# A change to a kernel

A Trainium2 kernel in raw Bass. Each change is traced through the code before it is run; then its result is given, and at the end why.

## The inputs

From the reference program:

~~~python
kernel_name = 'mk_pixart_seq_d4_seqx_r8_1f26ae'
~~~

The reference program's inputs, by name, type and shape:

~~~text
x: float32 [4, 256, 128]
cond_1024: float32 [4, 128]
ctx_1024: float32 [4, 1601, 128]
L0_xcond_ln_gamma: float32 [128]
L0_xcond_ln_beta: float32 [128]
L0_xcond_Wq: float32 [128, 128]
L0_xcond_Wk: float32 [128, 128]
L0_xcond_Wv: float32 [128, 128]
L0_xcond_router_W: float32 [384, 3]
L0_xcond_router_b: float32 [3]
L0_xcond_e_w1: float32 [3, 384, 256]
L0_xcond_e_b1: float32 [3, 256]
L0_xcond_e_w2: float32 [3, 256, 128]
L0_xcond_e_b2: float32 [3, 128]
L0_xcond_gate_w1: float32 [384, 128]
L0_xcond_gate_b1: float32 [128]
L0_xcond_gate_w2: float32 [128, 128]
L0_xcond_gate_b2: float32 [128]
L0_xcond_out_w: float32 [128, 128]
L0_xcond_out_b: float32 [128]
L1_xcond_ln1_g: float32 [128]
L1_xcond_ln1_b: float32 [128]
L1_xcond_aff1_w: float32 [128, 256]
L1_xcond_aff1_b: float32 [256]
L1_xcond_ln2_g: float32 [128]
L1_xcond_ln2_b: float32 [128]
L1_xcond_aff2_w: float32 [128, 256]
L1_xcond_aff2_b: float32 [256]
L1_xcond_sa_qw: float32 [128, 128]
L1_xcond_sa_qb: float32 [128]
L1_xcond_sa_kw: float32 [128, 128]
L1_xcond_sa_kb: float32 [128]
L1_xcond_sa_vw: float32 [128, 128]
L1_xcond_sa_vb: float32 [128]
L1_xcond_sa_ow: float32 [128, 128]
L1_xcond_sa_ob: float32 [128]
L1_xcond_ca_qw: float32 [128, 128]
L1_xcond_ca_qb: float32 [128]
L1_xcond_ca_kw: float32 [128, 128]
L1_xcond_ca_kb: float32 [128]
L1_xcond_ca_vw: float32 [128, 128]
L1_xcond_ca_vb: float32 [128]
L1_xcond_ca_ow: float32 [128, 128]
L1_xcond_ca_ob: float32 [128]
L1_xcond_ffn_w1: float32 [128, 512]
L1_xcond_ffn_b1: float32 [512]
L1_xcond_ffn_w2: float32 [512, 128]
L1_xcond_ffn_b2: float32 [128]
L2_xcond_ln1_w: float32 [256, 128]
L2_xcond_ln1_b: float32 [256]
L2_xcond_ln2_w: float32 [256, 128]
L2_xcond_ln2_b: float32 [256]
L2_xcond_ln3_w: float32 [256, 128]
L2_xcond_ln3_b: float32 [256]
L2_xcond_qkv_w: float32 [384, 128]
L2_xcond_sa_out_w: float32 [128, 128]
L2_xcond_q_w: float32 [128, 128]
L2_xcond_k_w: float32 [128, 128]
L2_xcond_v_w: float32 [128, 128]
L2_xcond_ca_out_w: float32 [128, 128]
L2_xcond_ffn_w1: float32 [512, 128]
L2_xcond_ffn_b1: float32 [512]
L2_xcond_ffn_w2: float32 [128, 512]
L2_xcond_ffn_b2: float32 [128]
L3_xcond_w_ada: float32 [128, 1152]
L3_xcond_b_ada: float32 [1152]
L3_xcond_w_qkv: float32 [128, 384]
L3_xcond_b_qkv: float32 [384]
L3_xcond_w_so: float32 [128, 128]
L3_xcond_b_so: float32 [128]
L3_xcond_w_q: float32 [128, 128]
L3_xcond_b_q: float32 [128]
L3_xcond_w_kv: float32 [128, 256]
L3_xcond_b_kv: float32 [256]
L3_xcond_w_co: float32 [128, 128]
L3_xcond_b_co: float32 [128]
L3_xcond_w_m1: float32 [128, 1024]
L3_xcond_b_m1: float32 [1024]
L3_xcond_w_m2: float32 [512, 128]
L3_xcond_b_m2: float32 [128]
~~~

## The kernel

This version passes the check below. Parts that the changes do not touch are left out, as marked.

~~~python
import numpy as np
import concourse.bass as bass
from concourse import mybir
F32 = mybir.dt.float32
BF16 = mybir.dt.bfloat16
ALU = mybir.AluOpType
ACT = mybir.ActivationFunctionType
AX = mybir.AxisListType
P = 128
D = 128
HEADS, HD = 16, 8
GROUP = 4
GROUPS = HEADS // GROUP
BATCHES, TOK, CTX = 4, 256, 1601
PAIR = 2
N = PAIR * TOK
CTX_TILES = -(-CTX // P)
SHIFT, WIN = 32, 64
TOPK = 16
# ... lines 20 to 24 left out
SCALE = float(np.float32(1.0) / np.sqrt(np.float32(HD)))
LOW = -3.0e38
BY_DIM = np.array([(h, d) for d in range(HD) for h in range(HEADS)])
BY_GROUP = np.array([(GROUP * g + j, d) for g in range(GROUPS) for d in range(HD) for j in range(GROUP)])
# ... lines 29 to 65 left out
class SemaphoreSet:
    def __init__(self, nc, name, n):
        self.sems = [nc.alloc_semaphore(f"{name}{i}") for i in range(n)]
        self.range = range(self.sems[0].num, self.sems[0].num + n)
        self.used = 0
    def take(self, n=1):
        got = self.sems[self.used:self.used + n]
        self.used += n
        return got[0] if n == 1 else got
def build_program(nc, x_in, ctx_in, cond_in, weights_in, modw_in, bias_in, const_in, rope_in, out, last_stage=99):
# ... lines 76 to 80 left out
    ident = sb("ident", [P, P])
# ... lines 82 to 88 left out
    tmp_a = sb("tmp_a", [P, N])
# ... lines 90 to 96 left out
    k_room = sb("k_room", [P, 3 * GROUP * CTX], BF16)
    values = sb("values", [P, PAIR * CTX_TILES, VROW])
    attn_tok = sb("attn_tok", [P, PAIR, 2, D])
    attn = sb("attn", [P, N])
    heads_out = sb("heads_out", [P, TOK])
# ... lines 102 to 104 left out
    neg_parts = sb("neg_parts", [P, 2, 2, 3, GROUP], BF16)
    neg_rows = [sb(f"neg_rows{i}", [24, P], BF16) for i in range(2)]
    sums_inv = sb("sums_inv", [P, 2, GROUP])
    shared = sb("shared", [P, 9920])
    slots = [k_room[:, i * GROUP * CTX:(i + 1) * GROUP * CTX] for i in range(3)]
    slots.append(shared[:, 9920 - GROUP * CTX // 2:9920].bitcast(BF16))
    k_stack = [v.rearrange("p (j n) -> p j n", j=GROUP) for v in slots]
    k_tokens = k_room[:, 0:HEADS * N].rearrange("p (h n) -> p h n", h=HEADS)
    def part(first, shape):
        size = int(np.prod(shape))
        v = shared[:, first:first + size]
# ... lines 116 to 127 left out
    probs = [part(1024 * i, [GROUP, TOK]) for i in range(4)]
# ... lines 129 to 131 left out
    v0 = part(PAIR * CTX, [PAIR * CTX_TILES, D])
    probs0 = [part(PAIR * CTX + PAIR * CTX_TILES * D + TOK * i, [TOK]) for i in range(3)]
    neg_row0 = shared[0:1, 7424:7424 + N]
    untaken = [part(CTX * i, [CTX]) for i in range(2)]
    weight_e = [part(CTX * (2 + i), [CTX]) for i in range(2)]
    probs_t = [part(4 * CTX + CTX_TILES * P * i, [CTX_TILES, P]) for i in range(2)]
    best = sb("best", [P, 2, TOPK + 1])
    ps = nc.alloc_psum_tensor("ps", [P, 8, 512], F32)
# ... lines 140 to 142 left out
    def bias(name, i=0):
# ... lines 144 to 155 left out
    def tile_rows(t):
        return min(P, CTX - t * P)
    def load_constants():
        s, other = semaphores()
        loaded, cond_loaded, filled, silu_done, mod_ready, biased, step = [s.take() for _ in range(7)]
        with nc.Block() as block:
            @block.sync
            def _(sp):
# ... lines 164 to 167 left out
                sp.dma_start(ident[:, :], const_in[:, 0:P]).then_inc(loaded, 16)
# ... lines 169 to 182 left out
            def _(dve):
# ... lines 184 to 186 left out
                dve.tensor_copy(ident16[:, :], ident[:, :])
# ... lines 188 to 211 left out
    def load_pair(pair):
        s, other = semaphores()
        loaded, copied, made = s.take(), s.take(), s.take()
        with nc.Block() as block:
# ... lines 216 to 223 left out
            def _(dve):
# ... lines 225 to 228 left out
                for i, name in enumerate(("1aff1", "1aff2")):
                    for b in range(PAIR):
                        dve.tensor_scalar(lnw[:, i, b, 0:1], modc(name, b, 0), bias(f"1g{i + 1}"), None, ALU.mult)
                        dve.scalar_tensor_tensor(lnw[:, i, b, 1:2], modc(name, b, 0), bias(f"1b{i + 1}"),
# ... lines 233 to 255 left out
    def layer_norm(eps, affine):
# ... lines 257 to 259 left out
        with nc.Block() as block:
# ... lines 261 to 269 left out
            def _(act):
                act.wait_ge(centred, 1)
                act.activation(tmp_b[:, :], tmp_a[:, :], ACT.Square).then_inc(squared, 1)
                act.wait_ge(var_ready, 1)
                act.wait_ge(mean_ready, 1)
                act.activation(tmp_b[:, :], var, ACT.Sqrt, bias=eps_col[eps]).then_inc(root_done, 1)
            @block.vector
            def _(dve):
                dve.wait_ge(mean_ready, 1)
                dve.tensor_tensor(tmp_a[:, :], x[:, :], mean, ALU.subtract).then_inc(centred, 1)
# ... lines 280 to 283 left out
                dve.tensor_tensor(tmp_a[:, :], tmp_a[:, :], tmp_b[:, :], ALU.mult).then_inc(scaled, 1)
                dve.wait_ge(scaled, 1)
                for b in range(PAIR):
                    scale, shift = affine(b)
                    dve.tensor_scalar(normed[:, b * TOK:(b + 1) * TOK], tmp_a[:, b * TOK:(b + 1) * TOK],
                                      scale, shift, ALU.mult, ALU.add).then_inc(done, 1)
    def dense(jobs):
        s, other = semaphores()
        product_ready, emptied = s.take(), s.take()
        with nc.Block() as block:
# ... lines 294 to 297 left out
            def _(pe):
                for i, (terms, dst, func, b) in enumerate(jobs):
                    if i >= 4:
                        pe.wait_ge(emptied, i - 3)
                    for k, (lhs, rhs) in enumerate(terms):
# ... lines 303 to 305 left out
            def _(act):
                for i, (terms, dst, func, b) in enumerate(jobs):
                    act.wait_ge(product_ready, i + 1)
                    act.activation(dst, ps[:, i % 4, 0:dst.shape[1]], func, bias=b).then_inc(emptied, 1)
    def add_to_x(terms, b_col, gate=None):
        s, other = semaphores()
        product_ready, gated, added = s.take(), s.take(), s.take()
        with nc.Block() as block:
# ... lines 314 to 317 left out
            def _(pe):
                for k, (lhs, rhs) in enumerate(terms):
# ... lines 320 to 322 left out
            def _(dve):
# ... lines 324 to 331 left out
                for b in range(PAIR):
                    cols = slice(b * TOK, (b + 1) * TOK)
                    dve.tensor_scalar(tmp_a[:, cols], ps[:, 0, cols], b_col, gate(b), ALU.add, ALU.mult) \
                        .then_inc(gated, 1)
                dve.wait_ge(gated, PAIR)
                dve.tensor_tensor(x[:, :], tmp_a[:, :], x[:, :], ALU.add).then_inc(added, 1)
    def project_heads(split_jobs, value_jobs, w_v, rope=False, load_rope=False, fourth_slot=False):
        s, other = semaphores()
        (proj_ready, exact_done, hi_done, rest_done, mid_done, lo_done, turned, rotated, v_ready, v_done,
         rope_loaded, filled) = [s.take() for _ in range(12)]
        with nc.Block() as block:
# ... lines 343 to 354 left out
            def _(pe):
                v_next = 0
                def value_group(i):
                    if i >= 2:
                        pe.wait_ge(v_done, i - 1)
                    for k, (src, tile) in enumerate(value_jobs[i]):
                        mm = pe.matmul(ps[0:src.shape[1], 4 + i % 2, k * D:(k + 1) * D], src, w_v, start=True, stop=True)
                    mm.then_inc(v_ready, 1)
                for c, (src, wk, wr, b, cos, sin, dst) in enumerate(split_jobs):
# ... lines 364 to 380 left out
            def _(act):
                v_next = 0
                def value_group(i):
                    act.wait_ge(v_ready, i + 1)
                    jobs = value_jobs[i]
                    rows, tile = jobs[0][0].shape[1], jobs[0][1]
                    dst = values[0:rows, tile:tile + len(jobs), 0:HEADS * VH] \
                        .rearrange("p t (h c) -> p t h c", c=VH)[:, :, :, 0:HD]
                    src = ps[0:rows, 4 + i % 2, 0:len(jobs) * D].rearrange("p (t h d) -> p t h d", t=len(jobs), d=HD)
                    for k in range(len(jobs)):
                        mm = act.copy(dst[:, k], src[:, k])
                    mm.then_inc(v_done, 1)
                for c, (src, wk, wr, b, cos, sin, dst) in enumerate(split_jobs):
                    n = src.shape[1]
                    if rope:
                        act.wait_ge(rotated, c + 1)
                        act.copy(dst[:, 0, :], split_f[:, c % 2, 0:n]).then_inc(hi_done, 1)
                    else:
                        act.wait_ge(proj_ready, c + 1)
                        if c >= 2:
                            act.wait_ge(rest_done, c - 1)
                        act.activation(split_f[:, c % 2, 0:n], ps[:, c % 2, 0:n], ACT.Identity, bias=b) \
                            .then_inc(exact_done, 1)
                        act.activation(dst[:, 0, :], ps[:, c % 2, 0:n], ACT.Identity, bias=b).then_inc(exact_done, 1)
# ... lines 405 to 411 left out
            def _(dve):
                if load_rope:
                    dve.wait_ge(rope_loaded, 16)
                for c, (src, wk, wr, b, cos, sin, dst) in enumerate(split_jobs):
# ... lines 416 to 426 left out
                    dve.tensor_tensor(rest, exact, dst[:, 0, :], ALU.subtract).then_inc(rest_done, 1)
                    dve.wait_ge(rest_done, c + 1)
# ... lines 429 to 442 left out
    def load_keys(sp, u, ring, terms, copies):
        b, g, slot = u // GROUPS, u % GROUPS, u % ring
        for i in range(3):
            sp.dma_start(k_stack[slot][8 * i:8 * i + 8, :, :],
                         k_parts[32 * g:32 * g + 32, i, b * CTX:(b + 1) * CTX]).then_inc(terms[slot], 16)
        sp.wait_ge(terms[slot], 48 * (u // ring + 1))
        for j in (1, 2):
            sp.dma_start(k_stack[slot][24 * j:24 * j + 24, :, :], k_stack[slot][0:24, :, :]) \
                .then_inc(copies[slot], 16)
    HALF = (CTX + 1) // 2
    def attention(kind, v_bias):
        s, other = semaphores()
        cross = kind == "cross"
        tiles = CTX_TILES if cross else 2
        units = PAIR * GROUPS
        steps = units * tiles
# ... lines 459 to 461 left out
        (st_ready, exp_done, pv_done, a_ready, max_done, small, neg_ready, neg_turned, rows_ready,
         o_copied, o_turned, normalised, all_turned, inverted, cleared) = [s.take() for _ in range(15)]
        chunks = {"cross": 16, "self": 2, "window": 1}[kind]
        smalls = 4 if cross else 3
        keys_of = tile_rows if cross else (lambda t: P)
        a_at = [round(chunks * t / tiles) for t in range(tiles + 1)]
        def key(rows, u, j, at, n):
            b, g = u // GROUPS, u % GROUPS
            if cross:
                return k_stack[u % 4][0:rows, j, at:at + n]
            return k_tokens[0:rows, 4 * g + j, b * TOK + at:b * TOK + at + n]
        def query(rows, u, j, at, n):
            b, g = u // GROUPS, u % GROUPS
            return q_stack[0:rows, 4 * g + j, b * TOK + at:b * TOK + at + n]
        with nc.Block() as block:
            @block.sync
            def _(sp):
                sp.sem_clear(other)
                def rows_out(u):
                    b, g = u // GROUPS, u % GROUPS
                    sp.wait_ge(rows_ready, u + 1)
                    for qt in range(2):
                        sp.dma_start(q_stack[96:99, 4 * g:4 * g + 4, b * TOK + qt * P:b * TOK + (qt + 1) * P],
                                     neg_rows[u % 2][12 * qt:12 * qt + 12, :]).then_inc(neg_loaded[u % 2], 16)
                if cross:
# ... lines 487 to 491 left out
                    for u in range(1, units):
                        rows_out(u)
                        if u + 3 < units:
                            sp.wait_ge(st_ready, 2 * tiles * u)
                            load_keys(sp, u + 3, 4, k_terms, k_copies)
                else:
                    load_token_keys(sp, k_terms[0], q_loaded)
                    for u in range(units):
                        rows_out(u)
            @block.tensor
            def _(pe):
                def phase_a(u, c):
# ... lines 504 to 509 left out
                    if cross:
                        r, half = c // 2, c % 2
                        j, qt = r // 2, r % 2
                        for col in range(0, HALF - half, 512):
                            width = min(512, HALF - half - col)
                            mm = pe.matmul(ps[:, bank + col // 512, 0:width], query(SCORE_ROWS, u, j, qt * P, P),
                                           key(SCORE_ROWS, u, j, half * HALF + col, width), start=True, stop=True)
                    elif kind == "self":
                        for i in range(4):
                            j, qt = (4 * c + i) // 2, i % 2
                            mm = pe.matmul(ps[:, bank + i // 2, (i % 2) * TOK:(i % 2 + 1) * TOK],
                                           query(SCORE_ROWS, u, j, qt * P, P), key(SCORE_ROWS, u, j, 0, TOK),
                                           start=True, stop=True)
                    else:
                        for r in range(8):
                            j, qt = r // 2, r % 2
                            for h in range(2):
                                at = qt * P + h * WIN
# ... lines 528 to 538 left out
                def scores_t(n):
# ... lines 540 to 542 left out
                    rows = keys_of(t)
                    for hp in range(2):
                        if n >= 1:
                            pe.wait_ge(exp_done, 2 * n - 1 + hp)
                        for i in range(2):
# ... lines 548 to 554 left out
                            else:
                                mm = pe.matmul(ps[0:rows, 4 + hp, i * TOK:(i + 1) * TOK],
                                               key(MAX_ROWS, u, j, t * P, rows), query(MAX_ROWS, u, j, 0, TOK),
                                               start=True, stop=True)
                        mm.then_inc(st_ready, 1)
                def weighted(n):
                    u, t = n // tiles, n % tiles
                    b, g = u // GROUPS, u % GROUPS
                    rows = keys_of(t)
                    pe.wait_ge(exp_done, 2 * (n + 1))
                    if t == 0 and u >= 1:
                        pe.wait_ge(normalised, u)
                    for j in range(4):
                        lhs = values[0:rows, b * tiles + t, (4 * g + j) * VH:(4 * g + j) * VH + 32]
                        if kind == "window":
                            mm = pe.matmul(ps[32 * j:32 * j + 32, 6, t * P:(t + 1) * P], lhs,
                                           probs[n % 4][:, j, 0:P], start=True, stop=True)
                        else:
                            mm = pe.matmul(ps[32 * j:32 * j + 32, 6, 0:TOK], lhs, probs[n % 4][0:rows, j, :],
                                           start=(t == 0), stop=(t == tiles - 1))
                    mm.then_inc(pv_done, 1)
                def turn_heads(u):
                    pe.wait_ge(o_copied, u + 1)
                    for qt in range(2):
                        mm = pe.transpose(ps[:, 6, TOK + qt * P:TOK + (qt + 1) * P], heads_out[:, qt * P:(qt + 1) * P],
                                          ident[:, :])
                    mm.then_inc(o_turned, 1)
# ... lines 582 to 584 left out
                for u in range(2 if cross else units):
# ... lines 586 to 589 left out
                if not cross:
                    turn_maxima(units - 1)
                for n in range(steps + 2):
# ... lines 593 to 595 left out
                    if n > tiles and n % tiles == 2 % tiles:
                        turn_heads((n - 2) // tiles - 1)
                    if cross and n < steps:
                        if u + 2 < units:
                            for c in range(a_at[t], a_at[t + 1]):
                                phase_a(u + 2, c)
                        if t == 1 and u + 1 < units:
                            turn_maxima(u + 1)
                    if n >= 2:
                        weighted(n - 2)
                turn_heads(units - 1)
                pe.wait_ge(normalised, units)
                for i in range(2 * PAIR):
                    mm = pe.transpose(ps[:, 0, i * P:(i + 1) * P], attn_tok[:, i // 2, i % 2, :], ident[:, :])
                mm.then_inc(all_turned, 1)
            @block.vector
            def _(dve):
# ... lines 613 to 642 left out
                    dve.wait_ge(small, k + 1)
                    dve.scalar_tensor_tensor(rest, m, -1.0, parts[:, :, 0, :], ALU.mult, ALU.subtract) \
                        .then_inc(small, 1)
                    dve.wait_ge(small, k + 2)
                    dve.tensor_copy(parts[:, :, 1, :], rest).then_inc(small, 1)
                    dve.wait_ge(small, k + 3)
                    dve.tensor_tensor(parts[:, :, 2, :], rest, parts[:, :, 1, :], ALU.subtract).then_inc(neg_ready, 1)
                def heads_to_tokens(u):
                    b, g = u // GROUPS, u % GROUPS
                    dve.wait_ge(o_turned, u + 1)
                    got = ps[:, 6, TOK:2 * TOK].rearrange("p (t j c) -> p t j c", t=2, j=GROUP)
                    dve.reciprocal(sums_inv[:, :, :], got[:, :, :, HD]).then_inc(inverted, 1)
                    dve.wait_ge(inverted, u + 1)
                    dst = attn_tok[:, b, :, 32 * g:32 * g + 32].rearrange("p t (j d) -> p t j d", j=GROUP)
                    inv = sums_inv[:, :, :].unsqueeze(3).to_broadcast([P, 2, GROUP, HD])
                    dve.tensor_tensor(dst, got[:, :, :, 0:HD], inv, ALU.mult).then_inc(normalised, 1)
                if kind == "window":
                    for i in range(4):
                        dve.memset(probs[i][:, :, 0:P], 0.0).then_inc(cleared, 1)
                if cross:
                    maxima_of(0)
                    maxima_of(1)
                    for u in range(units):
                        if u + 2 < units:
                            maxima_of(u + 2, u - 1 if u >= 1 else None)
                        elif u >= 1:
                            heads_to_tokens(u - 1)
                    heads_to_tokens(units - 1)
                else:
                    for u in range(units):
                        maxima_of(u)
                    for u in range(units):
                        heads_to_tokens(u)
            @block.scalar
            def _(act):
                def rows_of_maxima(u):
                    act.wait_ge(neg_turned, u + 1)
                    if u >= 2:
                        act.wait_ge(neg_loaded[u % 2], 32 * (u // 2))
                    act.copy(neg_rows[u % 2][:, :], ps[0:24, 7, 0:P // 2].bitcast(BF16)).then_inc(rows_ready, 1)
                def copy_heads(u):
                    act.wait_ge(pv_done, (u + 1) * tiles)
                    if u >= 1:
                        act.wait_ge(o_turned, u)
                    act.copy(heads_out[:, :], ps[:, 6, 0:TOK]).then_inc(o_copied, 1)
                if kind == "window":
                    act.wait_ge(cleared, 4)
                for u in range(1 if cross else units):
                    rows_of_maxima(u)
                for n in range(steps):
                    u, t = n // tiles, n % tiles
                    rows = keys_of(t)
                    if n >= 4:
                        act.wait_ge(pv_done, n - 3)
                    for hp in range(2):
                        act.wait_ge(st_ready, 2 * n + hp + 1)
                        if kind == "window":
                            for h in range(2):
                                half = slice(h * WIN, (h + 1) * WIN)
                                src = ps[half, 4 + hp, 0:2 * WIN].rearrange("p (j q) -> p j q", j=2)
                                e = act.activation(probs[n % 4][half, 2 * hp:2 * hp + 2, half], src,
                                                   ACT.Exp, scale=SCALE)
                        else:
                            src = ps[0:rows, 4 + hp, :].rearrange("p (j q) -> p j q", j=2)
                            e = act.activation(probs[n % 4][0:rows, 2 * hp:2 * hp + 2, :], src,
                                               ACT.Exp, scale=SCALE)
                        e.then_inc(exp_done, 1)
                    if t == 1 and u >= 1:
                        copy_heads(u - 1)
                    if cross and t == 1 and u + 1 < units:
                        rows_of_maxima(u + 1)
                copy_heads(units - 1)
                act.wait_ge(all_turned, 1)
                b_ap = 0.0 if v_bias is None else v_bias
                act.activation(attn[:, :], ps[:, 0, :], ACT.Identity, bias=b_ap).then_inc(o_copied, 1)
    def top_attention(v_bias):
        s, other = semaphores()
        q_loaded = s.take()
        k_terms, k_copies = s.take(3), s.take(3)
        (s_ready, top8, taken8, top16, taken16, e_done, rest_done, weight_done, t_ready, t_copied,
# ... lines 723 to 730 stand in the diff
            def _(sp):
                sp.sem_clear(other)
                load_keys(sp, 0, 3, k_terms, k_copies)
                load_queries(sp, q_loaded)
                for u in range(1, units):
                    if u >= 3:
                        sp.wait_ge(s_ready, 8 * (u - 2))
                    load_keys(sp, u, 3, k_terms, k_copies)
            @block.tensor
            def _(pe):
                def score_tile(i):
                    u, r = i // 8, i % 8
                    b, g, slot, j, qt = u // GROUPS, u % GROUPS, u % 3, r // 2, r % 2
                    if r == 0:
                        pe.wait_ge(k_copies[slot], 32 * (u // 3 + 1))
                    if i >= 1:
                        pe.wait_ge(e_done, i)
                    for col in range(0, CTX, 512):
                        width = min(512, CTX - col)
                        mm = pe.matmul(ps[:, col // 512, 0:width],
                                       q_stack[0:SCORE_ROWS, 4 * g + j, b * TOK + qt * P:b * TOK + (qt + 1) * P],
                                       k_stack[slot][0:SCORE_ROWS, j, col:col + width], start=True, stop=True)
# ... lines 753 to 774 stand in the diff
                        mm = pe.matmul(ps[32 * j:32 * j + 32, 6, qt * P:(qt + 1) * P],
                                       values[0:rows, b * CTX_TILES + t, h * VH:h * VH + 32],
                                       probs_t[i % 2][0:rows, t, :], start=(t == 0), stop=(t == CTX_TILES - 1))
                    mm.then_inc(pv_done, 1)
# ... lines 779 to 797 stand in the diff
                mm.then_inc(all_turned, 1)
            @block.vector
            def _(dve):
# ... lines 801 to 807 stand in the diff
                    inv = sums_inv[:, :, :].unsqueeze(3).to_broadcast([P, 2, GROUP, HD])
                    dve.tensor_tensor(dst, got[:, :, :, 0:HD], inv, ALU.mult).then_inc(normalised, 1)
                for i in range(total):
                    top, left = best[:, i % 2, :], untaken[i % 2]
                    dve.wait_ge(s_ready, i + 1)
                    if i >= 2:
                        dve.wait_ge(e_done, i - 1)
                        dve.wait_ge(rest_done, i - 1)
                    dve.max(top[:, 0:8], scores).then_inc(top8, 1)
                    if i >= 2:
                        dve.wait_ge(weight_done, i - 1)
                    dve.wait_ge(top8, i + 1)
                    dve.tensor_scalar(top[:, TOPK:TOPK + 1], top[:, 0:1], -SCALE, None, ALU.mult)
                    dve.match_replace(left, top[:, 0:8], scores, LOW).then_inc(taken8, 1)
                    dve.wait_ge(taken8, i + 1)
# ... lines 823 to 843 stand in the diff
                        act.wait_ge(o_turned, u)
                    act.copy(heads_out[:, :], ps[:, 6, 0:TOK]).then_inc(o_copied, 1)
                for i in range(total + 1):
                    if i < total:
# ... lines 848 to 865 stand in the diff
            def _(pool):
                for i in range(total):
                    pool.wait_ge(rest_done, i + 1)
                    pool.wait_ge(e_done, i + 1)
                    pool.tensor_tensor(weight_e[i % 2], weight_e[i % 2], untaken[i % 2], ALU.subtract) \
                        .then_inc(weight_done, 1)
    def project_prototypes():
        jobs = [([(w("0q"), normed[:, :])], tmp_a[:, :])]
        flat = ctx[:, :, :].rearrange("p b n -> p (b n)")
        k_flat = k0.rearrange("p b n -> p (b n)")
        for c in range(0, PAIR * CTX, 512):
            n = min(512, PAIR * CTX - c)
            jobs.append(([(w("0k"), flat[:, c:c + n])], k_flat[:, c:c + n]))
        for b in range(PAIR):
            for t in range(CTX_TILES):
                rows = tile_rows(t)
                jobs.append(([(ctx[:, b, t * P:t * P + rows], w("0v"))], v0[0:rows, b * CTX_TILES + t, :]))
        s, other = semaphores()
        product_ready, act_emptied, dve_emptied = s.take(), s.take(), s.take()
        with nc.Block() as block:
            @block.sync
            def _(sp):
                sp.sem_clear(other)
            @block.tensor
            def _(pe):
                for i, (terms, dst) in enumerate(jobs):
                    if i >= 4:
                        pe.wait_ge(act_emptied if i % 2 == 0 else dve_emptied, (i - 4) // 2 + 1)
                    lhs, rhs = terms[0]
                    pe.matmul(ps[0:dst.shape[0], i % 4, 0:dst.shape[1]], lhs, rhs, start=True, stop=True) \
                        .then_inc(product_ready, 1)
            @block.scalar
            def _(act):
                for i, (terms, dst) in enumerate(jobs):
                    if i % 2 == 0:
                        act.wait_ge(product_ready, i + 1)
                        act.copy(dst, ps[0:dst.shape[0], i % 4, 0:dst.shape[1]]).then_inc(act_emptied, 1)
            @block.vector
            def _(dve):
                for i, (terms, dst) in enumerate(jobs):
                    if i % 2 == 1:
                        dve.wait_ge(product_ready, i + 1)
                        dve.tensor_copy(dst, ps[0:dst.shape[0], i % 4, 0:dst.shape[1]]).then_inc(dve_emptied, 1)
    def prototype_attention():
        s, other = semaphores()
        (a_ready, max_done, neg_ready, neg_turned, row_ready, st_ready, exp_done, pv_done, batch_done, inverted,
         scaled) = [s.take() for _ in range(11)]
        scale0 = float(D) ** -0.5
        tiles = CTX_TILES
        with nc.Block() as block:
            @block.sync
            def _(sp):
                sp.sem_clear(other)
            @block.tensor
            def _(pe):
                for b in range(PAIR):
                    for r in range(4):
                        n = b * 4 + r
                        qt, half = r // 2, r % 2
                        bank = 2 * (n % 2)
                        if n >= 2:
                            pe.wait_ge(max_done, n - 1)
                        for col in range(0, HALF - half, 512):
                            width = min(512, HALF - half - col)
                            mm = pe.matmul(ps[:, bank + col // 512, 0:width],
                                           tmp_a[:, b * TOK + qt * P:b * TOK + (qt + 1) * P],
                                           k0[:, b, half * HALF + col:half * HALF + col + width], start=True, stop=True)
                        mm.then_inc(a_ready, 1)
                pe.wait_ge(neg_ready, 1)
                for i in range(4):
                    mm = pe.transpose(ps[0:1, 4, i * P:(i + 1) * P], max8[:, i:i + 1], ident[:, :])
                mm.then_inc(neg_turned, 1)
                pe.wait_ge(row_ready, 1)
                for n in range(PAIR * tiles + 1):
                    if n < PAIR * tiles:
                        b, t = n // tiles, n % tiles
                        rows = tile_rows(t)
                        if n >= 2:
                            pe.wait_ge(exp_done, n - 1)
                        st = ps[0:rows, n % 2, 0:TOK]
                        pe.matmul(st, k0[:, b, t * P:t * P + rows], tmp_a[:, b * TOK:(b + 1) * TOK],
                                  start=True, stop=False)
                        pe.matmul(st, ones[0:1, 0:rows], neg_row0[:, b * TOK:(b + 1) * TOK],
                                  start=False, stop=True).then_inc(st_ready, 1)
                    if n >= 1:
                        m = n - 1
                        b, t = m // tiles, m % tiles
                        rows = tile_rows(t)
                        pe.wait_ge(exp_done, n)
                        pe.matmul(ps[:, 4 + 2 * b, 0:TOK], v0[0:rows, m, :], probs0[m % 3][0:rows, :],
                                  start=(t == 0), stop=(t == tiles - 1))
                        pe.matmul(ps[:, 5 + 2 * b, 0:TOK], ones[0:rows, :], probs0[m % 3][0:rows, :],
                                  start=(t == 0), stop=(t == tiles - 1)).then_inc(pv_done, 1)
            @block.vector
            def _(dve):
# ... lines 961 to 972 left out
                for b in range(PAIR):
                    cols = slice(b * TOK, (b + 1) * TOK)
                    dve.wait_ge(pv_done, (b + 1) * tiles)
# ... lines 976 to 980 left out
            def _(act):
                for n in range(PAIR * tiles):
                    rows = tile_rows(n % tiles)
                    act.wait_ge(st_ready, n + 1)
                    if n >= 3:
                        act.wait_ge(pv_done, n - 2)
                    act.activation(probs0[n % 3][0:rows, :], ps[0:rows, n % 2, 0:TOK], ACT.Exp, scale=scale0) \
                        .then_inc(exp_done, 1)
    def route():
# ... lines 990 to 992 left out
        with nc.Block() as block:
# ... lines 994 to 1004 left out
            def _(dve):
# ... lines 1006 to 1012 left out
                dve.tensor_tensor(tmp_a[:, :], router_p[:, 0, :], router_p[:, 1, :], ALU.max).then_inc(step, 1)
                dve.wait_ge(step, 1)
                dve.tensor_tensor(tmp_a[:, :], tmp_a[:, :], router_p[:, 2, :], ALU.max).then_inc(step, 1)
                dve.wait_ge(step, 2)
                for e in range(3):
                    dve.tensor_tensor(router_p[:, e, :], router_p[:, e, :], tmp_a[:, :], ALU.subtract).then_inc(step, 1)
# ... lines 1019 to 1023 left out
                dve.reciprocal(tmp_a[:, :], tmp_b[:, :]).then_inc(step, 1)
                dve.wait_ge(step, 8)
                for e in range(3):
                    dve.tensor_tensor(router_p[:, e, :], router_p[:, e, :], tmp_a[:, :], ALU.mult).then_inc(step, 1)
            @block.scalar
            def _(act):
                for e in range(3):
                    act.wait_ge(step, 3 + e)
                    act.activation(router_p[:, e, :], router_p[:, e, :], ACT.Exp).then_inc(exp_done, 1)
    def hidden_of_experts():
        s, other = semaphores()
        product_ready, emptied = s.take(), s.take()
        with nc.Block() as block:
# ... lines 1037 to 1040 left out
            def _(pe):
                for i in range(7):
                    if i >= 4:
                        pe.wait_ge(emptied, 2 * (i - 3))
                    for k, rhs in enumerate((normed[:, :], attn[:, :])):
# ... lines 1046 to 1049 left out
            def _(act):
                for i in range(7):
                    act.wait_ge(product_ready, i + 1)
                    for b in range(PAIR):
                        cols = slice(b * TOK, (b + 1) * TOK)
                        col = modc("0gate1", b) if i == 6 else modc("0e1", b, i)
                        act.activation(hidden[:, i, cols], ps[:, i % 4, cols], ACT.Silu, bias=col).then_inc(emptied, 1)
    def mix_experts():
        s, other = semaphores()
        product_ready, gate_done, weighed, mixed, out_ready, gated, added = [s.take() for _ in range(7)]
        with nc.Block() as block:
# ... lines 1061 to 1064 left out
            def _(pe):
# ... lines 1066 to 1071 left out
                pe.matmul(ps[:, 4, :], w("0out"), tmp_a[:, :], start=True, stop=True).then_inc(out_ready, 1)
            @block.scalar
            def _(act):
                act.wait_ge(product_ready, 4)
                act.activation(tmp_b[:, :], ps[:, 3, :], ACT.Sigmoid, bias=bias("0gate2")).then_inc(gate_done, 1)
            @block.vector
            def _(dve):
                for e in range(3):
                    dve.wait_ge(product_ready, e + 1)
                    dst = tmp_a[:, :] if e == 0 else router_p[:, e, :]
                    dve.scalar_tensor_tensor(dst, ps[:, e, :], bias("0e2", e), router_p[:, e, :], ALU.add, ALU.mult) \
                        .then_inc(weighed, 1)
                for e in (1, 2):
# ... lines 1085 to 1087 left out
                    dve.tensor_tensor(tmp_a[:, :], tmp_a[:, :], router_p[:, e, :], ALU.add).then_inc(mixed, 1)
                dve.wait_ge(out_ready, 1)
                dve.wait_ge(gate_done, 1)
                dve.scalar_tensor_tensor(tmp_b[:, :], ps[:, 4, :], bias("0out"), tmp_b[:, :], ALU.add, ALU.mult) \
# ... lines 1092 to 1094 left out
    def swiglu():
        s, other = semaphores()
        product_ready, silu_done, multiplied = s.take(), s.take(), s.take()
        with nc.Block() as block:
# ... lines 1099 to 1113 left out
            def _(act):
                for c in range(4):
                    act.wait_ge(product_ready, 2 * c + 1)
                    act.activation(hidden[:, c, :], ps[:, (2 * c) % 4, :], ACT.Silu, bias=bias("3f1", c)) \
                        .then_inc(silu_done, 1)
            @block.vector
            def _(dve):
                for c in range(4):
                    dve.wait_ge(product_ready, 2 * c + 2)
                    dve.wait_ge(silu_done, c + 1)
                    dve.scalar_tensor_tensor(hidden[:, c, :], ps[:, (2 * c + 1) % 4, :], bias("3f1", 4 + c),
                                             hidden[:, c, :], ALU.add, ALU.mult).then_inc(multiplied, 1)
    ctx_flat = ctx[:, :, :].rearrange("p b n -> p (b n)")
    def self_jobs(src, layer, rope=False):
        jobs = []
        for n, dst in (("sq", q_parts[:, :, :]), ("sk", k_parts[:, :, 0:N])):
# ... lines 1130 to 1134 left out
            else:
                jobs.append((src, w(f"{layer}{n}"), None, bias(f"{layer}{n}"), None, None, dst))
        values_ = [[(src[:, i * P:(i + 1) * P], i) for i in range(4)]]
        return jobs, values_
    def cross_jobs(src, layer, rope=False):
# ... lines 1140 to 1142 left out
        else:
            jobs = [(src, w(f"{layer}cq"), None, bias(f"{layer}cq"), None, None, q_parts[:, :, :])]
        for b in range(PAIR):
            for c in range(0, CTX, 512):
# ... lines 1147 to 1151 left out
                else:
                    jobs.append((ctx[:, b, c:c + n], w(f"{layer}ck"), None, bias(f"{layer}ck"), None, None, dst))
        groups = []
        for b in range(PAIR):
            for first in range(0, CTX_TILES, 4):
                groups.append([(ctx[:, b, t * P:t * P + tile_rows(t)], b * CTX_TILES + t)
                               for t in range(first, min(first + 4, CTX_TILES))])
# ... lines 1159 to 1164 left out
    with nc.Fori(0, BATCHES // PAIR) as pair:
        first_turn = turn[0]
        load_pair(pair)
        layer_norm(1e-5, lambda b: (bias("0g"), bias("0b")))
# ... lines 1169 to 1173 left out
        if last_stage >= 1:
            layer_norm(1e-5, lambda b: (lnw[:, 0, b, 0:1], lnw[:, 0, b, 1:2]))
            project_heads(*self_jobs(normed[:, :], 1), w("1sv"))
            attention("self", bias("1sv"))
            add_to_x([(w("1so"), attn[:, :])], bias("1so"))
        if last_stage >= 2:
            project_heads(*cross_jobs(x[:, :], 1), w("1cv"), fourth_slot=True)
            attention("cross", bias("1cv"))
            add_to_x([(w("1co"), attn[:, :])], bias("1co"))
        if last_stage >= 3:
            layer_norm(1e-5, lambda b: (lnw[:, 1, b, 0:1], lnw[:, 1, b, 1:2]))
            dense([([(w("1f1", i), normed[:, :])], hidden[:, i, :], ACT.Gelu, bias("1f1", i)) for i in range(4)])
            add_to_x([(w("1f2", i), hidden[:, i, :]) for i in range(4)], bias("1f2"))
# ... lines 1187 to 1191 left out
        if last_stage >= 5:
# ... lines 1193 to 1197 left out
            dense([([(w("2f1", i), normed[:, :])], hidden[:, i, :], ACT.Gelu, bias("2f1", i)) for i in range(4)])
            add_to_x([(w("2f2", i), hidden[:, i, :]) for i in range(4)], bias("2f2"))
        if last_stage >= 6:
            layer_norm(1e-6, lambda b: (modc("3ada", b, 1), modc("3ada", b, 0)))
            project_heads(*self_jobs(normed[:, :], 3), w("3sv"))
            attention("window", bias("3sv"))
            add_to_x([(w("3so"), attn[:, :])], bias("3so"), lambda b: modc("3ada", b, 2))
        if last_stage >= 7:
            layer_norm(1e-6, lambda b: (modc("3ada", b, 4), modc("3ada", b, 3)))
            project_heads(*cross_jobs(normed[:, :], 3), w("3cv"))
            top_attention(bias("3cv"))
            add_to_x([(w("3co"), attn[:, :])], bias("3co"), lambda b: modc("3ada", b, 5))
        if last_stage >= 8:
            layer_norm(1e-6, lambda b: (modc("3ada", b, 7), modc("3ada", b, 6)))
            swiglu()
            add_to_x([(w("3f2", i), hidden[:, i, :]) for i in range(4)], bias("3f2"), lambda b: modc("3ada", b, 8))
# ... lines 1214 to 1288 left out
def kernel(**inputs):
# ... lines 1290 to 1297 left out
    got = np.asarray(r.results[0]["out_0"])
    return np.roll(got.transpose(0, 2, 1).reshape(BATCHES, TOK, D), SHIFT, axis=1)
~~~

## The check

Each version is built for the chip and then run in the instruction-level simulator with its race detector on. The run must end, and the outputs must be finite and agree with the reference within bounds. A version can fail by a data race, a semaphore race, a deadlock, NaN or inf, wrong values, a read of memory that it has not written, or a refusal by the build. The simulator fills memory that was never written with NaN and refuses most reads of bytes that still belong to an earlier tile. The race detector takes semaphore waits and drains, with what follows from them, as order. Queue order serves between TensorE's matmuls and transposes, except in the row-tile case below; on another engine it does not order a compute instruction's write after an earlier compute instruction's read, whatever the distance. It also counts as data races, when nothing orders them, two engines on one PSUM bank and 32-partition quadrant, reads included; two matmuls from different row tiles of one tiling mode into one bank and quadrant; and two Pool instructions in which different Q7 cores both read or both write the same 16 partitions, the cores being counted from each operand's start partition. A wait on an engine's compute instruction covers its earlier compute instructions. Most reads of SBUF or PSUM bytes last written under another tensor's name are refused, padding included.

## Change 1, to the kernel above

~~~diff
--- before.py
+++ after.py
@@ -723,8 +723,10 @@
          pv_done, o_copied, o_turned, inv_done, normalised, all_turned) = [s.take() for _ in range(16)]
         units = PAIR * GROUPS
         total = units * 8
-        quads = [(q, min(4, CTX_TILES - q)) for q in range(0, CTX_TILES, 4)]
-        nq = len(quads)
+        def turned_at(t):
+            return ps[:, (4, 5, 7, 4)[t // 4], (t % 4) * P:(t % 4 + 1) * P]
+        turned_heads = ps[:, 4, TOK:2 * TOK]
+        heads_tok = tmp_a[:, 0:TOK]
         scores = ps[:, 0:4, :].rearrange("p a b -> p (a b)")[:, 0:CTX]
         with nc.Block() as block:
             @block.sync
@@ -753,22 +755,25 @@
                     mm.then_inc(s_ready, 1)
                 def turn_weights(i):
                     pe.wait_ge(weight_done, i + 1)
-                    for q, (first, count) in enumerate(quads):
-                        n = i * nq + q
-                        if n >= 2:
-                            pe.wait_ge(t_copied, n - 1)
-                        for k in range(count):
-                            t = first + k
-                            rows = tile_rows(t)
-                            mm = pe.transpose(ps[0:rows, 4 + n % 2, k * P:(k + 1) * P],
-                                              weight_e[i % 2][:, t * P:t * P + rows], ident[:, :])
-                        mm.then_inc(t_ready, 1)
+                    if i >= 1:
+                        pe.wait_ge(t_copied, 3 * i)
+                    for t in range(12):
+                        mm = pe.transpose(turned_at(t), weight_e[i % 2][:, t * P:(t + 1) * P], ident[:, :])
+                        if t in (7, 11):
+                            mm.then_inc(t_ready, 1)
+                def turn_last(i):
+                    pe.wait_ge(t_copied, 3 * i + 1)
+                    rows = tile_rows(12)
+                    mm = pe.transpose(turned_at(12)[0:rows, :], weight_e[i % 2][:, 12 * P:12 * P + rows], ident[:, :])
+                    if i % 8 == 2 and i > 8:
+                        mm = turn_heads(i // 8 - 1)
+                    mm.then_inc(t_ready, 1)
                 def weighted(i):
                     u, r = i // 8, i % 8
                     b, g, j, qt = u // GROUPS, u % GROUPS, r // 2, r % 2
-                    pe.wait_ge(t_copied, (i + 1) * nq)
+                    pe.wait_ge(t_copied, 3 * (i + 1))
                     if r == 0 and u >= 1:
-                        pe.wait_ge(normalised, u)
+                        pe.wait_ge(o_copied, u)
                     for t in range(CTX_TILES):
                         rows = tile_rows(t)
                         h = 4 * g + j
@@ -779,19 +784,20 @@
                 def turn_heads(u):
                     pe.wait_ge(o_copied, u + 1)
                     for qt in range(2):
-                        mm = pe.transpose(ps[:, 6, TOK + qt * P:TOK + (qt + 1) * P], heads_out[:, qt * P:(qt + 1) * P],
+                        mm = pe.transpose(turned_heads[:, qt * P:(qt + 1) * P], heads_out[:, qt * P:(qt + 1) * P],
                                           ident[:, :])
-                    mm.then_inc(o_turned, 1)
+                    return mm
                 pe.wait_ge(q_loaded, 16 * 9)
-                for i in range(total + 2):
+                for i in range(total + 3):
                     if i < total:
                         score_tile(i)
-                    if i > 2 and (i - 2) % 8 == 0:
-                        turn_heads((i - 2) // 8 - 1)
-                    if i >= 2:
+                    if 2 <= i < total + 2:
                         turn_weights(i - 2)
-                        weighted(i - 2)
-                turn_heads(units - 1)
+                    if i >= 3:
+                        weighted(i - 3)
+                    if 2 <= i < total + 2:
+                        turn_last(i - 2)
+                turn_heads(units - 1).then_inc(t_ready, 1)
                 pe.wait_ge(normalised, units)
                 for i in range(2 * PAIR):
                     mm = pe.transpose(ps[:, 7, i * P:(i + 1) * P], attn_tok[:, i // 2, i % 2, :], ident[:, :])
@@ -801,7 +807,7 @@
                 def heads_to_tokens(u):
                     b, g = u // GROUPS, u % GROUPS
                     dve.wait_ge(o_turned, u + 1)
-                    got = ps[:, 6, TOK:2 * TOK].rearrange("p (t j c) -> p t j c", t=2, j=GROUP)
+                    got = heads_tok.rearrange("p (t j c) -> p t j c", t=2, j=GROUP)
                     dve.reciprocal(sums_inv[:, :, :], got[:, :, :, HD]).then_inc(inv_done, 1)
                     dve.wait_ge(inv_done, u + 1)
                     dst = attn_tok[:, b, :, 32 * g:32 * g + 32].rearrange("p t (j d) -> p t j d", j=GROUP)
@@ -823,21 +829,28 @@
                     dve.max(top[:, 8:16], left).then_inc(top16, 1)
                     dve.wait_ge(top16, i + 1)
                     dve.match_replace(left, top[:, 8:16], left, LOW).then_inc(taken16, 1)
-                    if i % 8 == 1 and i > 8:
+                    if i % 8 == 5 and i > 12:
                         heads_to_tokens(i // 8 - 1)
                 heads_to_tokens(units - 1)
             @block.scalar
             def _(act):
                 def copy_turned(i):
-                    for q, (first, count) in enumerate(quads):
-                        n = i * nq + q
-                        rows = tile_rows(first)
-                        act.wait_ge(t_ready, n + 1)
-                        if q == 0 and i >= 2:
-                            act.wait_ge(pv_done, i - 1)
-                        act.copy(probs_t[i % 2][0:rows, first:first + count, :],
-                                 ps[0:rows, 4 + n % 2, 0:count * P].rearrange("p (t q) -> p t q", t=count)) \
-                            .then_inc(t_copied, 1)
+                    rows, slot = tile_rows(12), probs_t[i % 2]
+                    act.wait_ge(t_ready, 3 * i + 1)
+                    if i >= 2:
+                        act.wait_ge(pv_done, i - 1)
+                    act.copy(slot[:, 0:8, :], ps[:, 4:6, :].rearrange("p a (t q) -> p (a t) q", t=4)) \
+                        .then_inc(t_copied, 1)
+                    act.wait_ge(t_ready, 3 * i + 2)
+                    act.copy(slot[:, 8:12, :], ps[:, 7, :].rearrange("p (t q) -> p t q", t=4)).then_inc(t_copied, 1)
+                    act.wait_ge(t_ready, 3 * i + 3)
+                    if i % 8 == 2 and i > 8:
+                        copy_turned_heads(i // 8 - 1)
+                    act.copy(slot[0:rows, 12, :], turned_at(12)[0:rows, :]).then_inc(t_copied, 1)
+                def copy_turned_heads(u):
+                    if u >= 1:
+                        act.wait_ge(normalised, u)
+                    act.copy(heads_tok, turned_heads).then_inc(o_turned, 1)
                 def copy_heads(u):
                     act.wait_ge(pv_done, 8 * (u + 1))
                     if u >= 1:
@@ -848,18 +861,19 @@
                         top, left = best[:, i % 2, :], untaken[i % 2]
                         act.wait_ge(taken8, i + 1)
                         if i >= 2:
-                            act.wait_ge(t_ready, (i - 1) * nq)
+                            act.wait_ge(t_ready, 3 * (i - 1))
                         act.activation(weight_e[i % 2], scores, ACT.Exp, bias=top[:, TOPK:TOPK + 1], scale=SCALE) \
                             .then_inc(e_done, 1)
-                    if i >= 9 and i % 8 == 1 and i < total:
+                        act.wait_ge(taken16, i + 1)
+                        act.activation(left, left, ACT.Exp, bias=top[:, TOPK:TOPK + 1], scale=SCALE) \
+                            .then_inc(rest_done, 1)
+                    if i >= 10 and i % 8 == 2 and i < total:
                         copy_heads(i // 8 - 1)
                     if i >= 1:
                         copy_turned(i - 1)
-                    if i < total:
-                        act.wait_ge(taken16, i + 1)
-                        act.activation(left, left, ACT.Exp, bias=top[:, TOPK:TOPK + 1], scale=SCALE) \
-                            .then_inc(rest_done, 1)
                 copy_heads(units - 1)
+                act.wait_ge(t_ready, 3 * total + 1)
+                copy_turned_heads(units - 1)
                 act.wait_ge(all_turned, 1)
                 act.activation(attn[:, :], ps[:, 7, :], ACT.Identity, bias=v_bias).then_inc(o_copied, 1)
             @block.gpsimd
~~~

### Trace

1. Hunks, all in `top_attention`.
- H1: `quads` goes. Adds `turned_at(t)` (banks 4, 5, 7, 4), `turned_heads` = bank 4 columns 256:512, `heads_tok` = `tmp_a[:, 0:256]`.
- H2: `turn_weights(i)` does 12 transposes with two `t_ready` increments; `turn_last(i)` does tile 12, plus `turn_heads` when i%8==2 and i>8, with one increment. `weighted` waits `t_copied` 3(i+1) and `o_copied` u instead of `normalised` u.
- H3: `turn_heads` writes bank 4 and no longer increments `o_turned`. The PE loop runs total+3 trips, with `weighted` lagging by 3.
- H4: `heads_to_tokens` reads `heads_tok` and moves to i%8==5, i>12.
- H5: `copy_turned` has three copies; `copy_turned_heads` is new and increments `o_turned`.
- H6: the ACT loop is reordered: the second Exp comes earlier, `copy_heads` moves to i%8==2, and the tail is new.

2. Constants. units = 2·4 = 8, total = 64, CTX_TILES = 13, tile_rows(12) = 1601−1536 = 65. PE trip p issues score(p), TW(p−2), weighted(p−3), TL(p−2). ACT trip a issues Exp(a), rest(a), possibly copy_heads, then copy_turned(a−1). TW and TL stand for `turn_weights` and `turn_last`.

3. Counts. `t_ready` gets 3 per tile, 192 in all, and the final `turn_heads` makes 193, which matches `act.wait_ge(t_ready, 3 * total + 1)`. `t_copied` gets 3 per tile. `o_turned` is incremented at i = 10, 18, …, 58 (u = 0..6) and once in the tail, 8 in all. `o_copied` is incremented at a = 10..58 and in the tail, 8 before the last activation. Each semaphore has one producing engine.

4. First trips: does the new order of waits allow progress?
- PE p=0: score(0). DVE i=0 runs max and match_replace, raising `taken8` and `taken16` to 1.
- ACT a=0: Exp(0), rest(0). Pool gives `weight_done` = 1.
- PE p=1: score(1) waits `e_done` 1, met.
- ACT a=1: Exp(1) (i<2, no `t_ready` wait), rest(1), then copy_turned(0) waits `t_ready` 1.
- PE p=2: score(2) waits `e_done` 2, given by Exp(1). TW(0) raises `t_ready` to 2. TL(0) waits `t_copied` 1, given by ACT's first copy, and raises `t_ready` to 3. ACT finishes with `t_copied` = 3.
- ACT a=2: Exp(2) waits `t_ready` 3·1 = 3, met. DVE i=2 needs `e_done` 1, `rest_done` 1, `weight_done` 1, all met. copy_turned(1) waits `t_ready` 4.
- PE p=3: score(3) needs `e_done` 3. TW(1) needs `weight_done` 2 and `t_copied` 3. weighted(0) needs `t_copied` 3. TL(1) needs `t_copied` 4, ACT's first copy of tile 1.
- ACT a=3: copy_turned(2) waits `t_ready` 7 (PE p=4) and `pv_done` 1 (PE p=3). Both arrive.

The steady state is that ACT trip a pairs with PE trip a+1, which holds TW(a−1), weighted(a−2) and TL(a−1).

5. Unit boundary: can `copy_heads(0)` get its wait? It stands in ACT a=10 before copy_turned(9), with `act.wait_ge(pv_done, 8 * (u + 1))` = 8, which needs weighted(7). That is in PE p=10: score(10) needs `e_done` 10 (Exp(9), a=9); TW(8) needs `t_copied` 24 (copy_turned(7), a=8); weighted(7) needs 24. All of these precede a=10 on ACT, so the wait is met. weighted(8) in PE p=11 waits `o_copied` 1, given at a=10 before copy_turned(9), and `t_copied` 27 from a=9. `turn_heads(0)` in TL(10), PE p=12, waits `o_copied` 1, long met. No cycle forms here.

6. Later boundaries. `copy_heads(1)` at a=18 waits `o_turned` 1, given in copy_turned(10) at a=11. `copy_turned_heads(1)` in copy_turned(18), a=19, waits `normalised` 1. DVE gives it after i=13, having waited `o_turned` 1 from a=11. DVE i=13 needs only score(13) and ACT a≤12. The last inner case is u=6: copy at a=59, DVE at i=61. This closes.

7. Tail. PE p=64: TW(62), weighted(61), TL(62), paired with a=63. p=65: TW(63), weighted(62), TL(63), paired with a=64; copy_turned(63) waits `pv_done` 62, met at p=64. p=66: weighted(63). `copy_heads(7)` waits `pv_done` 64 and `o_turned` 7. The final `turn_heads(7)` waits `o_copied` 8, an ACT instruction after all bank-4 copies, so bank 4 is free. `copy_turned_heads(7)` waits `normalised` 7, DVE normalises, PE waits `normalised` 8 and transposes into bank 7, whose last reader is also covered by `o_copied` 8.

8. PSUM banks. The Trainium skill, "PSUM — Partial Sum Buffer", states that two engines on one bank and quadrant collide even at different columns.
- Banks 4 and 5: TW(i) waits `t_copied` 3i, the third copy of tile i−1, which covers the earlier copies and `copy_turned_heads`, placed before it.
- ACT's first copy reads banks 4 and 5 after t=7, while PE writes t=8..11 into bank 7 and weighted into bank 6.
- TL(i) writes bank 4 after `t_copied` 3i+1. ACT then touches bank 7, and returns to bank 4 only after `t_ready` 3i+3, which sits on the last transpose. The same page says matmuls complete in program order, so earlier transposes are done.
- `turned_at(12)` uses columns 0:128 and `turned_heads` 256:512, which are disjoint.
- Bank 6: `copy_heads(u)` lies between `pv_done` 8(u+1) and `o_copied` u+1, the wait of the next weighted. DVE no longer reads bank 6, so dropping `normalised` there loses nothing.
- Banks 0–3: score(i) waits `e_done` i; Exp waits `taken8`, after DVE's reads. CTX ends at column 1601, inside bank 3.

9. Row tiles. Every transpose input has 128 partitions. weighted's last tile has 65 rows from partition 0 and writes bank 6 only, next to matmuls that also start at row 0. No pair from different row tiles arises.

10. SBUF.
- `weight_e[i%2]`: Exp(i) waits `t_ready` 3(i−1), TL(i−2), the last reader. Pool's write was waited on by TW(i−2).
- `probs_t[i%2]`: the write waits `pv_done` i−1, that is weighted(i−2); weighted(i) reads after `t_copied` 3(i+1). Shapes: `slot[:, 0:8, :]` against two banks of 4×128; tile 12 is written and read on 65 rows.
- `heads_out`: rewritten after `o_turned` u, which follows `t_ready` on `turn_heads(u−1)`.
- `heads_tok`: written under `tmp_a` before DVE's read through `o_turned` u+1; rewritten after `normalised` u. No printed line uses `tmp_a` elsewhere in this block.
- `left` and `best`: DVE i waits `e_done`, `rest_done` and `weight_done` at i−1, unchanged. rest(i) still waits `taken16` i+1.
- `sums_inv`: the next reciprocal waits `o_turned` u+1, whose copy waited `normalised` u.

11. Legality. The first copy reads two banks in one instruction; the Trainium skill, "Advanced Engine Details and Errata", states that trn2 allows this. `"p a (t q) -> p (a t) q"` merges strides 512 and 128×4, which are contiguous. The 128-column slices of `weight_e` end at 1536. DVE's multiply now has two SBUF inputs, both starting at partition 0. Values: tiles t map to slots 0..12 in order, and `got` keeps its layout.

12. No fault was found. The riskiest new access is TL(i) with `turn_heads` writing bank 4 between ACT's reads, closed by `pe.wait_ge(t_copied, 3 * i + 1)` before it and `act.wait_ge(t_ready, 3 * i + 3)` after it. The version is forecast to pass.

Verdict before the run: it passes the check (chance of passing: 85 in 100).

### Result

The version passed the check.

## Why change 1 passed

A near version failed with a data race:

~~~text
PsumBankConflict: PSUM bank conflict (core 0): DVE READ(ps) and the earlier PE WRITE(ps) both use PSUM bank 3, partitions 0-31, and nothing orders them: the earlier instruction is PE instruction #3437 and engine DVE is only synchronized with PE instructions through #3424.
Prior Instruction I-9765 :  PE Matmult out=[dt.float32@ps_set+1664:[[4096, 65], [1, 128]]] in=[dt.float32@ident_set:[[128, 128], [1, 128]], dt.float32@shared_set+4738:[[9920, 128], [1, 65]]] start_tensor_calc=True stop_tensor_calc=True is_transpose=True tile_size=(128, 128) tile_position=(0, 0)  update:S[odd15]++1
[cut]
~~~

From that version to this one (the hunks that bear on the fault; 3 others are left out):

~~~diff
--- before.py
+++ after.py
@@ -725,10 +725,7 @@
         total = units * 8
         def turned_at(t):
-            if t < 8:
-                return ps[:, 4 + t // 4, (t % 4) * P:(t % 4 + 1) * P]
-            return ps[:, 7, (t - 8) * P:(t - 7) * P] if t < 12 else ps[:, 3, P:2 * P]
-        turned_heads = ps[:, 3, 2 * P:4 * P]
-        def sums(u):
-            return ps[:, 6, (u % 2) * TOK:(u % 2 + 1) * TOK]
+            return ps[:, (4, 5, 7, 4)[t // 4], (t % 4) * P:(t % 4 + 1) * P]
+        turned_heads = ps[:, 4, TOK:2 * TOK]
+        heads_tok = tmp_a[:, 0:TOK]
         scores = ps[:, 0:4, :].rearrange("p a b -> p (a b)")[:, 0:CTX]
         with nc.Block() as block:
@@ -760,21 +757,26 @@
                     pe.wait_ge(weight_done, i + 1)
                     if i >= 1:
-                        pe.wait_ge(t_copied, 2 * i)
-                    for t in range(CTX_TILES):
-                        rows = tile_rows(t)
-                        mm = pe.transpose(turned_at(t)[0:rows, :], weight_e[i % 2][:, t * P:t * P + rows], ident[:, :])
-                        if t == 7:
+                        pe.wait_ge(t_copied, 3 * i)
+                    for t in range(12):
+                        mm = pe.transpose(turned_at(t), weight_e[i % 2][:, t * P:(t + 1) * P], ident[:, :])
+                        if t in (7, 11):
                             mm.then_inc(t_ready, 1)
+                def turn_last(i):
+                    pe.wait_ge(t_copied, 3 * i + 1)
+                    rows = tile_rows(12)
+                    mm = pe.transpose(turned_at(12)[0:rows, :], weight_e[i % 2][:, 12 * P:12 * P + rows], ident[:, :])
+                    if i % 8 == 2 and i > 8:
+                        mm = turn_heads(i // 8 - 1)
                     mm.then_inc(t_ready, 1)
                 def weighted(i):
                     u, r = i // 8, i % 8
                     b, g, j, qt = u // GROUPS, u % GROUPS, r // 2, r % 2
-                    pe.wait_ge(t_copied, 2 * (i + 1))
-                    if r == 0 and u >= 2:
-                        pe.wait_ge(o_copied, u - 1)
+                    pe.wait_ge(t_copied, 3 * (i + 1))
+                    if r == 0 and u >= 1:
+                        pe.wait_ge(o_copied, u)
                     for t in range(CTX_TILES):
                         rows = tile_rows(t)
                         h = 4 * g + j
-                        mm = pe.matmul(sums(u)[32 * j:32 * j + 32, qt * P:(qt + 1) * P],
+                        mm = pe.matmul(ps[32 * j:32 * j + 32, 6, qt * P:(qt + 1) * P],
                                        values[0:rows, b * CTX_TILES + t, h * VH:h * VH + 32],
                                        probs_t[i % 2][0:rows, t, :], start=(t == 0), stop=(t == CTX_TILES - 1))
@@ -794,9 +794,9 @@
                     if 2 <= i < total + 2:
                         turn_weights(i - 2)
-                    if i > 3 and (i - 3) % 8 == 0:
-                        turn_heads((i - 3) // 8 - 1)
                     if i >= 3:
                         weighted(i - 3)
-                turn_heads(units - 1)
+                    if 2 <= i < total + 2:
+                        turn_last(i - 2)
+                turn_heads(units - 1).then_inc(t_ready, 1)
                 pe.wait_ge(normalised, units)
                 for i in range(2 * PAIR):
@@ -836,35 +836,43 @@
             def _(act):
                 def copy_turned(i):
-                    act.wait_ge(t_ready, 2 * i + 1)
+                    rows, slot = tile_rows(12), probs_t[i % 2]
+                    act.wait_ge(t_ready, 3 * i + 1)
                     if i >= 2:
                         act.wait_ge(pv_done, i - 1)
-                    act.copy(probs_t[i % 2][:, 0:8, :], ps[:, 4:6, :].rearrange("p a (t q) -> p (a t) q", t=4)) \
+                    act.copy(slot[:, 0:8, :], ps[:, 4:6, :].rearrange("p a (t q) -> p (a t) q", t=4)) \
                         .then_inc(t_copied, 1)
-                    act.wait_ge(t_ready, 2 * i + 2)
-                    act.copy(probs_t[i % 2][:, 8:12, :], ps[:, 7, :].rearrange("p (t q) -> p t q", t=4))
-                    rows = tile_rows(12)
-                    act.copy(probs_t[i % 2][0:rows, 12, :], turned_at(12)[0:rows, :]).then_inc(t_copied, 1)
+                    act.wait_ge(t_ready, 3 * i + 2)
+                    act.copy(slot[:, 8:12, :], ps[:, 7, :].rearrange("p (t q) -> p t q", t=4)).then_inc(t_copied, 1)
+                    act.wait_ge(t_ready, 3 * i + 3)
+                    if i % 8 == 2 and i > 8:
+                        copy_turned_heads(i // 8 - 1)
+                    act.copy(slot[0:rows, 12, :], turned_at(12)[0:rows, :]).then_inc(t_copied, 1)
+                def copy_turned_heads(u):
+                    if u >= 1:
+                        act.wait_ge(normalised, u)
+                    act.copy(heads_tok, turned_heads).then_inc(o_turned, 1)
                 def copy_heads(u):
                     act.wait_ge(pv_done, 8 * (u + 1))
                     if u >= 1:
                         act.wait_ge(o_turned, u)
-                    act.copy(heads_out[:, :], sums(u)).then_inc(o_copied, 1)
-                for i in range(total + 2):
+                    act.copy(heads_out[:, :], ps[:, 6, 0:TOK]).then_inc(o_copied, 1)
+                for i in range(total + 1):
                     if i < total:
                         top, left = best[:, i % 2, :], untaken[i % 2]
                         act.wait_ge(taken8, i + 1)
                         if i >= 2:
-                            act.wait_ge(t_ready, 2 * (i - 1))
+                            act.wait_ge(t_ready, 3 * (i - 1))
                         act.activation(weight_e[i % 2], scores, ACT.Exp, bias=top[:, TOPK:TOPK + 1], scale=SCALE) \
                             .then_inc(e_done, 1)
-                    if i >= 2:
-                        copy_turned(i - 2)
-                    if i >= 11 and i % 8 == 3 and i < total:
-                        copy_heads(i // 8 - 1)
-                    if i < total:
                         act.wait_ge(taken16, i + 1)
                         act.activation(left, left, ACT.Exp, bias=top[:, TOPK:TOPK + 1], scale=SCALE) \
                             .then_inc(rest_done, 1)
+                    if i >= 10 and i % 8 == 2 and i < total:
+                        copy_heads(i // 8 - 1)
+                    if i >= 1:
+                        copy_turned(i - 1)
                 copy_heads(units - 1)
+                act.wait_ge(t_ready, 3 * total + 1)
+                copy_turned_heads(units - 1)
                 act.wait_ge(all_turned, 1)
                 act.activation(attn[:, :], ps[:, 7, :], ACT.Identity, bias=v_bias).then_inc(o_copied, 1)
~~~

The rule is on the Trainium skill page "PSUM — Partial Sum Buffer", and the message agrees: two engines on one bank and quadrant collide even at disjoint columns. Thirteen weight tiles exceed banks 4, 5 and 7, so tile 12 is where the change could most easily break.

The near version put it in `ps[:, 3, P:2 * P]`. The message's offset 1664 is 3·512 + 128, on 65 partitions; its source 4738 is 2·1601 + 1536, tile 12 of `weight_e[0]`. `scores` spans 1601 columns, 65 of them in bank 3. When DVE reads them, the latest PE work it has waited for is `score_tile(i)`, through `s_ready`, while PE goes on from there to `turn_weights(i - 2)`. The gap from #3424 to #3437 is 13, matching 13 transposes, so the reader is likely `dve.max` or `match_replace` on `scores`. In the original kernel those reads were safe because the weight transposes used banks 4 and 5.

This version keeps bank 3 for scores through `(4, 5, 7, 4)[t // 4]` and `turned_heads = ps[:, 4, TOK:2 * TOK]`. The reuse of bank 4 is ordered by `pe.wait_ge(t_copied, 3 * i + 1)` before `turn_last` writes, `act.wait_ge(t_ready, 3 * i + 3)` before ACT reads, and `pe.wait_ge(t_copied, 3 * i)` before the next tile. On the chip: not run.

The trace in hindsight. Step 8 decided it: it listed each bank's engines and closed the reuse of bank 4 with the waits on `t_copied` 3i+1 and `t_ready` 3i+3.

One claim in step 6 is false: "DVE i=13 needs only score(13) and ACT a≤12". It also waits for Pool's `weight_done` 12, which follows rest(11), so no cycle forms.

Step 10 checked `tmp_a` inside this block alone; its order against the earlier `layer_norm` use rests on block boundaries, which the trace did not examine. The run settles that, and step 11's two-bank copy, for the build and simulator only.

To carry over. When a change moves a TensorE output into spare columns of a PSUM bank, list every engine that touches that bank, including tensors such as `scores` that spill a few columns into it. Any two engines' accesses to one quadrant of it must be ordered, by semaphore waits or drains and what follows from them, in both directions where the bank is reused, since disjoint columns do not separate them.
